# A change to a kernel

A Trainium2 kernel in Tile for eight cores. Each change is traced through the code before it is run; then its result is given, and at the end why.

## The inputs

From the reference program:

~~~python
kernel_name = 'mk_perceiver_d1_seqx_r4_db39cf'
~~~

The reference program's inputs, by name, type and shape, before any split over the cores:

~~~text
x: bfloat16 [1, 256, 1024]
ctx_4096: bfloat16 [1, 4096, 1024]
L0_xattn_Wq: bfloat16 [1024, 4096]
L0_xattn_Wk: bfloat16 [1024, 512]
L0_xattn_Wv: bfloat16 [1024, 512]
L0_xattn_Wo: bfloat16 [4096, 1024]
L0_attn_qkv_w: bfloat16 [12288, 1024]
L0_attn_out_w: bfloat16 [1024, 4096]
L0_attn_gate_w: bfloat16 [4096, 1024]
L0_attn_norm_w: bfloat16 [4096]
L0_ffn_A: bfloat16 [4, 16, 1024]
L0_ffn_B: bfloat16 [4, 1024, 16]
L0_ffn_Wr: bfloat16 [4, 1024]
~~~

## The kernel

This version passes the check below.

~~~python
import math
import numpy as np
import ml_dtypes
import concourse.bass as bass
from concourse import mybir
BF = mybir.dt.bfloat16
F32 = mybir.dt.float32
ACT = mybir.ActivationFunctionType
ALU = mybir.AluOpType
CORES = ("core_a", "core_b", "hbm")
def input_shard_spec():
    return {
        "ctx_4096": (None, CORES, None),
        "L0_xattn_Wq": (None, CORES),
        "L0_xattn_Wo": (CORES, None),
        "L0_attn_qkv_w": (CORES, None),
        "L0_attn_out_w": (None, CORES),
        "L0_attn_gate_w": (CORES, None),
        "L0_attn_norm_w": (CORES,),
    }
def _decay_table():
    H = 32
    base = 1.0 / 2.0 ** (8.0 / H)
    factor = 1.0 - 1 / (32 - 1 + 1e-05) + 1e-05
    slope = base ** (np.arange(H) + 1.0) * factor
    f = np.arange(256)
    diff = f[None, :] - np.arange(128)[:, None]
    d = 0.125 * np.where(diff >= 0, np.exp(-slope[:, None, None] * np.maximum(diff, 0)), 0.0)
    d = d.reshape(8, 4, 128, 2, 128).transpose(0, 2, 3, 1, 4).reshape(8, 128, 1024)
    return np.ascontiguousarray(d).astype(ml_dtypes.bfloat16)
def kernel(tc, ins, outs):
    nc = tc.nc
    x = ins["x"][0]
    ctx = ins["ctx_4096"][0]
    Wq, Wk, Wv, Wo = (ins["L0_xattn_" + n] for n in ("Wq", "Wk", "Wv", "Wo"))
    qkv_w, out_w, gate_w, norm_w = (ins["L0_attn_" + n] for n in ("qkv_w", "out_w", "gate_w", "norm_w"))
    A, B, Wr = (ins["L0_ffn_" + n] for n in ("A", "B", "Wr"))
    out = outs[0][0]
    cbf = np.zeros((128, 256), np.float32)
    cbf[:, :128] = np.eye(128)
    cbf[:, 128:] = 1.0
    cst_bf = nc.inline_tensor(cbf.astype(ml_dtypes.bfloat16), name="cst_bf")
    a = np.arange(128)
    cst_m = nc.inline_tensor(((a[:, None] % 16 == a[None, :] % 16) * 0.125).astype(np.float32), name="cst_m")
    cst_d = nc.inline_tensor(_decay_table(), name="cst_d")
    from contextlib import ExitStack
    with ExitStack() as es:
        E = es.enter_context
        pool = E(tc.sbuf_pool(name="main", bufs=1))
        pp = E(tc.sbuf_pool(name="pt", bufs=8))
        sm = E(tc.sbuf_pool(name="small", bufs=1))
        phase = ExitStack()
        bank = [phase.enter_context(tc.psum_pool(name="pa", bufs=8))]
        def T(name, shape, dt=BF, p=None, tag=None):
            return (p or pool).tile(shape, dt, name=name, tag=tag or name)
        def PT():
            return bank[0].tile([128, 1024], BF, name="t", tag="t")
        def PF():
            return bank[0].tile([128, 512], F32, name="t", tag="t")
        E(tc.manual_schedule(engines={mybir.EngineType.PE, mybir.EngineType.Activation, mybir.EngineType.DVE, mybir.EngineType.Pool}))
        pid = nc.gpsimd.partition_id()
        cb = T("cb", [128, 256])
        xs = T("xs", [128, 2, 1024], tag="xs")
        cx = T("cx", [128, 4, 1024])
        wk = T("wk", [128, 8, 512])
        wv = T("wv", [128, 8, 512])
        wkg = T("wkg", [128, 8, 128])
        wvg = T("wvg", [128, 8, 128])
        wq = T("wq", [128, 8, 512])
        wo = T("wo", [128, 4, 1024])
        X = [None if j in (0, 1, 3, 4) else T("X%d" % j, [128, 64, 32]) for j in range(8)]
        ow = T("ow", [128, 8, 512])
        nw = T("nw", [128, 4])
        dt_ = T("dt", [128, 2, 4, 128])
        mm = T("mm", [128, 128], F32)
        aw = T("aw", [72, 1024])
        bnat = T("bnat", [128, 8, 64])
        xown = [T("xown%d" % t, [128, 128]) for t in range(2)]
        cr = ctx.rearrange("(p k) c -> p k c", k=4)
        wkr = Wk.rearrange("(k p) n -> p k n", p=128)
        wvr = Wv.rearrange("(k p) n -> p k n", p=128)
        nc.sync.dma_start(out=cx[:, 0, :], in_=cr[:, 0, :])
        nc.scalar.dma_start(out=cb[:], in_=cst_bf[:, :])
        nc.sync.dma_start(out=cx[:, 1, :], in_=cr[:, 1, :])
        nc.scalar.dma_start(out=cx[:, 2, :], in_=cr[:, 2, :])
        nc.sync.dma_start(out=cx[:, 3, :], in_=cr[:, 3, :])
        for i in range(4):
            (nc.scalar, nc.sync)[i % 2].dma_start(out=wk[:, 2 * i : 2 * i + 2, :], in_=wkr[:, 2 * i : 2 * i + 2, :])
        nc.sync.dma_start(out=xs[:], in_=x.rearrange("(t p) c -> p t c", t=2))
        for i in range(2):
            nc.sync.dma_start(out=wv[:, 4 * i : 4 * i + 4, :], in_=wvr[:, 4 * i : 4 * i + 4, :])
        nc.sync.dma_start(out=wq[:], in_=Wq.rearrange("(k p) n -> p k n", p=128))
        warm = sm.tile([128, 1], F32, name="warm")
        nc.vector.memset(warm[:], 0.0)
        wz = T("wz", [128, 512], tag="oS")
        nc.vector.memset(wz[:], 0.0)
        f = PF()
        for _ in range(6):
            nc.tensor.matmul(f[:], lhsT=wz[:, 0:128], rhs=wz[:], start=True, stop=True)
        nc.scalar.activation(out=warm[:], in_=warm[:], func=ACT.Exp)
        g = pid // 2
        gs = nc.gpsimd.snap(g * 128)
        nc.gpsimd.tensor_copy(out=wkg[:], in_=wk[:, :, bass.ds(gs, 128)])
        JS = (2, 0, 1, 3, 4, 5, 6, 7)
        SYNC = mybir.DependencyInfo(mybir.DependencyClass.Sync, mybir.DependencyReason.DATA)
        def late(o, i, after, eng=nc.sync):
            d = eng.dma_start(out=o, in_=i)
            tc.add_manual_dep(d.ins, after.ins.name, SYNC, reason="bulk loads behind the exchanges of K and V")
        def load_x(j, after):
            for J in range(4):
                c = 128 * j + 32 * J
                late(X[j][32 * J : 32 * J + 32, 0:48, :], qkv_w[:, c : c + 32].rearrange("(B a) e -> a B e", a=32), after)
        def loads_after_k(after):
            late(wo[:], Wo.rearrange("(h p) n -> p h n", p=128), after)
            load_x(2, after)
        def loads_after_v(after):
            pid_sp = nc.sync.partition_id()
            late(aw[0:64, :], A.rearrange("e r c -> (e r) c"), after)
            late(aw[64:68, :], Wr[:, :], after)
            late(aw[68:72, :], Wr[:, :], after)
            for j in JS[1:]:
                load_x(j, after)
            for t in range(2):
                late(xown[t][:], x[bass.ds(pid_sp * 16 + 128 * t, 16), :].rearrange("p (j n) -> j p n", j=8), after)
            late(mm[:], cst_m[:, :], after)
            for j in JS:
                for J in range(4):
                    c = 128 * j + 32 * J
                    late(X[j][32 * J : 32 * J + 32, 48:64, :], gate_w[:, c : c + 32].rearrange("(B a) e -> a B e", a=32), after)
            with nc.allow_non_contiguous_dma(reason="512 gains"):
                late(nw[:], norm_w.rearrange("(h p) -> p h", p=128), after)
            late(dt_[:].rearrange("p k h f -> p (k h f)"), cst_d[bass.ds(pid_sp, 1), :, :].rearrange("o p f -> p (o f)"), after)
            owr = out_w.rearrange("(k p) n -> p k n", p=128)
            for k in range(4):
                late(ow[:, 2 * k : 2 * k + 2, :], owr[:, 2 * k : 2 * k + 2, :], after)
            for e in range(4):
                late(bnat[:, :, e * 16 : e * 16 + 16], B[e].rearrange("(k p) r -> p k r", p=128), after)
        ident = cb[:, 0:128]
        ones = cb[:, 128:256]
        mhalf = T("mhalf", [128, 1], F32, sm)
        nc.gpsimd.memset(mhalf[:], -0.5)
        kb = T("kb", [128, 8, 512])
        vb = T("vb", [128, 8, 4, 128])
        kr = T("kr", [128, 8, 512])
        vr = T("vr", [128, 8, 512])
        pair = lambda name, shape, dt=BF, tag=None: [T("%s%d" % (name, t), shape, dt, tag=tag and "%s%d" % (tag, t)) for t in range(2)]
        y1 = pair("y1_", [128, 8, 128], tag="y")
        y1r = pair("y1r", [128, 8, 128])
        ho = pair("ho", [128, 8, 16])
        hT = pair("hT", [128, 8, 8, 16])
        y2 = pair("y2_", [128, 8, 128], tag="y")
        y2r = pair("y2r", [128, 8, 128])
        ss = pair("ss", [128, 8], F32)
        ssr = pair("ssr", [128, 8], F32)
        ex = pair("ex", [128, 72], F32)
        exr = pair("exr", [16, 8, 72], F32)
        fo = pair("fo", [128, 128])
        far = [T("far%d" % k, [128, 8 if k == 0 else 4, 128]) for k in range(3)]
        cc = E(
            tc.collective(
                replica_groups=[list(range(8))],
                shared_outs=[kr[:], vr[:]] + [b[t][:] for b in (y1r, hT, y2r, ssr, exr) for t in range(2)] + [f[:] for f in far],
                sems=15,
            )
        )
        def xchg(k, dst, src, **kw):
            inc = cc.remote_dma_broadcast_einops(dst, src, remote_sem=cc.sems[k], **kw)
            cc.wait_inc(cc.sems[k], inc, acquire=[dst])
        def ln_stats(src, n):
            st = sm.tile([128, 2, 6], F32, name="st%d" % n)
            mv = sm.tile([128, 2], F32, name="mv%d" % n)
            rs = sm.tile([128, 1], F32, name="rs%d" % n)
            for h in range(2):
                nc.vector.bn_stats(out=st[:, h, :], in_=src[:, h * 512 : h * 512 + 512])
            nc.vector.bn_aggr(out=mv[:], in_=st[:].rearrange("p a b -> p (a b)"))
            nc.vector.tensor_scalar(out=rs[:], in0=mv[:, 1:2], scalar1=1e-5, scalar2=None, op0=ALU.add)
            nc.gpsimd.tensor_tensor(out=rs[:], in0=rs[:], in1=mhalf[:], op=ALU.pow)
            return mv, rs
        def ln_apply(src, dst, mv, rs):
            nc.vector.tensor_scalar(out=dst, in0=src, scalar1=mv[:, 0:1], scalar2=rs[:], op0=ALU.subtract, op1=ALU.mult)
        xn = T("xn", [128, 2, 1024], tag="xn")
        xT = T("xT", [128, 8, 2, 128], tag="xT")
        cT = T("cT", [128, 8, 4, 128], tag="cT")
        for k in range(4):
            tp = PT()
            for j in range(8):
                nc.tensor.transpose(tp[:, j * 128 : j * 128 + 128], cx[:, k, j * 128 : j * 128 + 128], ident)
            (nc.scalar.copy if k % 2 else nc.vector.tensor_copy)(out=cT[:, :, k, :], in_=tp[:].rearrange("p (j n) -> p j n", j=8))
        ln = [ln_stats(xs[:, t, :], t) for t in range(2)]
        nc.gpsimd.tensor_copy(out=wvg[:], in_=wv[:, :, bass.ds(gs, 128)])
        ks = [PF() for _ in range(4)]
        def k_mm(gi, j):
            nc.tensor.matmul(ks[gi][:], lhsT=wk[:, j, gi * 128 : gi * 128 + 128], rhs=cT[:, j].rearrange("p k n -> p (k n)"), start=j == 0, stop=j == 7)
        for j in range(4):
            for gi in range(4):
                k_mm(gi, j)
        for gi in range(4):
            for j in range(4, 8):
                k_mm(gi, j)
            nc.vector.tensor_copy(out=kb[:, 2 * gi, :], in_=ks[gi][:])
            nc.scalar.copy(out=kb[:, 2 * gi + 1, :], in_=ks[gi][:])
        xchg(0, kr[:], kb[:], rearrange="R p S f -> S p R f")
        loads_after_k(cc.last_trigger)
        for t in range(2):
            ln_apply(xs[:, t, :], xn[:, t, :], *ln[t])
        vb2 = vb[:].rearrange("p (g u) k d -> p g u k d", u=2)
        def v_rows(k):
            f = PF()
            for j in range(8):
                nc.tensor.matmul(f[:], lhsT=cT[:, j, k, :], rhs=wv[:, j, :], start=j == 0, stop=j == 7)
            fv = f[:].rearrange("p (g d) -> p g d", g=4)
            nc.vector.tensor_copy(out=vb2[:, :, 0, k, :], in_=fv)
            nc.scalar.copy(out=vb2[:, :, 1, k, :], in_=fv)
        for k in range(3):
            v_rows(k)
        for t in range(2):
            tp = PT()
            for j in range(8):
                nc.tensor.transpose(tp[:, j * 128 : j * 128 + 128], xn[:, t, j * 128 : j * 128 + 128], ident)
            (nc.scalar.copy if t % 2 else nc.vector.tensor_copy)(out=xT[:, :, t, :], in_=tp[:].rearrange("p (j n) -> p j n", j=8))
        v_rows(3)
        xchg(1, vr[:], vb[:].rearrange("p s k d -> p s (k d)"), rearrange="R p S f -> S p R f")
        X01 = T("X01", [128, 2, 64, 32], tag="vb")
        X[0:2] = [X01[:, j] for j in range(2)]
        X34 = T("X34", [128, 2, 64, 32], tag="wq")
        X[3:5] = [X34[:, j] for j in range(2)]
        v_sent = cc.last_trigger
        loads_after_v(v_sent)
        qT = T("qT", [128, 2, 4, 128])
        for u in range(2):
            f = PF()
            for h in range(2):
                for j in range(8):
                    nc.tensor.matmul(f[:, h * 256 : h * 256 + 256], lhsT=wq[:, j, (2 * u + h) * 128 : (2 * u + h) * 128 + 128], rhs=xT[:, j].rearrange("p t n -> p (t n)"), start=j == 0, stop=j == 7)
            (nc.scalar.copy, nc.vector.tensor_copy)[u](out=qT[:, :, 2 * u : 2 * u + 2, :].rearrange("p t h n -> p h t n"), in_=f[:].rearrange("p (h t n) -> p h t n", h=2, t=2))
        kl = T("kl", [128, 256])
        vl = T("vl", [128, 256])
        f = PF()
        for j in range(8):
            nc.tensor.matmul(f[:, 0:256], lhsT=wkg[:, j, :], rhs=xT[:, j].rearrange("p t n -> p (t n)"), start=j == 0, stop=j == 7)
        nc.vector.tensor_copy(out=kl[:], in_=f[:, 0:256])
        f = PF()
        for t in range(2):
            for j in range(8):
                nc.tensor.matmul(f[:, t * 128 : t * 128 + 128], lhsT=xT[:, j, t, :], rhs=wvg[:, j, :], start=j == 0, stop=j == 7)
        nc.vector.tensor_copy(out=vl[:], in_=f[:, 0:256])
        ktiles = [(kl, kl[:, t * 128 : t * 128 + 128], vl[:, t * 128 : t * 128 + 128]) for t in range(2)]
        for k in range(4):
            for r in range(8):
                ktiles.append((kr, kr[:, r, k * 128 : k * 128 + 128], vr[:, r, k * 128 : k * 128 + 128]))
        NK = len(ktiles)
        scale = 1.0 / math.sqrt(128.0)
        phase.close()
        phase = ExitStack()
        po = E(tc.psum_pool(name="po", bufs=1, side="right", reuse_waits="tile"))
        bank[0] = E(tc.psum_pool(name="pm", bufs=1, side="right", reuse_waits="tile"))
        ps = phase.enter_context(tc.psum_pool(name="ps", bufs=3, reuse_waits="tile"))
        o = [PF(), po.tile([128, 512], F32, name="o1")]
        pts = []
        acc = pair("acc", [128, 3, 1024])
        NP = NK // 2
        GROUPS = ((nc.vector, (0, 3, 4, 6, 7)), (nc.vector, (9, 10, 12, 13, 15)), (nc.gpsimd, (1, 2, 5, 8, 11, 14)))
        def scores(n):
            t, i = divmod(n, NP)
            s = ps.tile([128, 1024], F32, name="s", tag="s")
            for u in range(2):
                nc.tensor.matmul(s[:, u * 512 : u * 512 + 512], lhsT=ktiles[2 * i + u][1], rhs=qT[:, t].rearrange("p h n -> p (h n)"), start=True, stop=True)
            p = pp.tile([128, 1024], BF, name="p", tag="p")
            nc.scalar.activation(out=p[:], in_=s[:], func=ACT.Exp, scale=scale)
            pts.append(p)
        def sums(n):
            t, i = divmod(n, NP)
            for k, (eng, members) in enumerate(GROUPS):
                if i in members[1:]:
                    first = i == members[1]
                    eng.tensor_add(out=acc[t][:, k, :], in0=pts[t * NP + members[0]][:] if first else acc[t][:, k, :], in1=pts[n][:])
        def av(n):
            t, i = divmod(n, NP)
            for u in range(2):
                nc.tensor.matmul(o[t][:], lhsT=ktiles[2 * i + u][2], rhs=pts[n][:, u * 512 : u * 512 + 512], start=i == 0 and u == 0, stop=i == NP - 1 and u == 1)
        wT = [T("wT%d" % k, [128, 2, 2048], tag=g) for k, g in enumerate(("cx", "cT", "wk", "wv"))]
        def w_cols(j, n0, n1):
            return wT[j // 2][:, j % 2, n0:n1]
        TRANSPOSES = [(j, k) for j in JS for k in range(3)] + [(j, 3) for j in JS]
        nblk = 0
        def blocks(n):
            nonlocal nblk
            for j, k in TRANSPOSES[nblk : nblk + n]:
                nc.vector.transpose(w_cols(j, 512 * k, 512 * k + 512), X[j][:, 16 * k : 16 * k + 16, :].rearrange("p b e -> p (b e)"))
            nblk += n
        def o_block(h, cp):
            tp = PT()
            for j in range(8):
                nc.tensor.transpose(tp[:, j * 128 : j * 128 + 128], ow[:, j, h * 128 : h * 128 + 128], ident)
            cp(out=owT[:, h, :], in_=tp[:])
        ENG = (mybir.EngineType.PE, mybir.EngineType.Activation, mybir.EngineType.DVE, mybir.EngineType.Pool, mybir.EngineType.SP)
        def in_range(sums, n):
            ok = sm.tile([128, 4], F32, name="ok%d" % n)
            okb = sm.tile([128, 1], BF, name="okb%d" % n)
            nc.vector.tensor_scalar(out=ok[:], in0=sums, scalar1=1e-18, scalar2=None, op0=ALU.is_ge)
            nc.vector.scalar_tensor_tensor(out=ok[:], in0=sums, scalar=1e18, in1=ok[:], op0=ALU.is_le, op1=ALU.mult)
            nc.vector.tensor_reduce(out=okb[:], in_=ok[:], axis=mybir.AxisListType.X, op=ALU.min)
            return okb
        def exact(q, dst):
            mx = pp.tile([128, 1024], BF, name="p", tag="p")[:, 0:512]
            sd = T("sd", [128, 3, 512], F32, tag="acc0")
            mb = T("mb", [128, 512], F32, tag="xs")
            mq8 = sm.tile([128, 4], BF, name="mq8", tag="mq8")
            def each(body):
                for t in range(2):
                    body(kl[:, t * 128 : t * 128 + 128], vl[:, t * 128 : t * 128 + 128])
                with tc.For_i(0, 4096, 128) as i:
                    body(kr[:].rearrange("p r f -> p (r f)")[:, bass.ds(i, 128)], vr[:].rearrange("p r f -> p (r f)")[:, bass.ds(i, 128)])
            def score(kap):
                f = PF()
                nc.tensor.matmul(f[:], lhsT=kap, rhs=q, start=True, stop=True)
                return f
            def pass_max(kap, vap):
                nc.vector.tensor_max(out=mx, in0=score(kap)[:], in1=mx)
            def pass_sum(kap, vap):
                nc.vector.tensor_sub(out=sd[:, 0, :], in0=score(kap)[:], in1=mb[:])
                p = pp.tile([128, 1024], BF, name="p", tag="p")
                nc.scalar.activation(out=p[:, 0:512], in_=sd[:, 0, :], func=ACT.Exp, scale=scale)
                for n, w in ((1, vap), (2, ones)):
                    f = PF()
                    nc.tensor.matmul(f[:], lhsT=w, rhs=p[:, 0:512], start=True, stop=True)
                    nc.vector.tensor_add(out=sd[:, n, :], in0=f[:], in1=sd[:, n, :])
            nc.vector.memset(mx, -3.0e38)
            each(pass_max)
            tp = PT()
            for c in range(4):
                nc.tensor.transpose(tp[:, c * 128 : c * 128 + 128], mx[:, c * 128 : c * 128 + 128], ident)
            nc.vector.tensor_reduce(out=mq8[:], in_=tp[:, 0:512].rearrange("p (c k) -> p c k", c=4), axis=mybir.AxisListType.X, op=ALU.max)
            f = PF()
            for c in range(4):
                nc.tensor.matmul(f[:, c * 128 : c * 128 + 128], lhsT=mq8[:, c : c + 1].to_broadcast([128, 128]), rhs=ident, start=True, stop=True)
            nc.vector.tensor_copy(out=mb[:], in_=f[:])
            nc.vector.memset(sd[:, 1:3, :], 0.0)
            each(pass_sum)
            nc.vector.reciprocal(out=sd[:, 2, :], in_=sd[:, 2, :])
            nc.vector.tensor_mul(out=dst, in0=sd[:, 1, :], in1=sd[:, 2, :])
        oS = pair("oS", [128, 512])
        oT = pair("oT", [128, 4, 128])
        rl = [sm.tile([128, 4], F32, name="rl%d" % t) for t in range(2)]
        rb = [sm.tile([128, 4], BF, name="rb%d" % t) for t in range(2)]
        def row_sums(t):
            l = PF()
            srcs = [acc[t][:, k, :] for k in range(3)] + [pts[t * NP + NP - 1][:]]
            for n, src in enumerate(srcs):
                for c in range(8):
                    nc.tensor.matmul(l[:, n * 8 + c : n * 8 + c + 1], lhsT=src[:, c * 128 : c * 128 + 128], rhs=ones[:, 0:1], start=True, stop=True)
            nc.vector.tensor_reduce(out=rl[t][:], in_=l[:, 0:32].rearrange("p (n h) -> p h n", h=4), axis=mybir.AxisListType.X, op=ALU.add)
            with nc.allow_low_precision("weights in bf16"):
                nc.vector.reciprocal(out=rb[t][:], in_=rl[t][:])
            okb[t] = in_range(rl[t][:], t)
        def normalise(t):
            R = PF()
            for h in range(4):
                nc.tensor.matmul(R[:, h * 128 : h * 128 + 128], lhsT=rb[t][:, h : h + 1].to_broadcast([128, 128]), rhs=ident, start=True, stop=True)
            nc.vector.tensor_mul(out=oT[t][:].rearrange("p h n -> p (h n)"), in0=R[:], in1=oS[t][:])
        def guard(t):
            fine = nc.values_load(cnt[t][0:1, 0:1], engines=ENG, min_val=0, max_val=128)
            with tc.If(fine != 128):
                exact(qT[:, t].rearrange("p h n -> p (h n)"), oT[t][:].rearrange("p h n -> p (h n)"))
        def project(lhs, w, y, u, cp):
            cps = cp if isinstance(cp, tuple) else (cp,)
            n = 512 // len(cps)
            for k, c in enumerate(cps):
                f = PF()
                a = u * 512 + k * n
                for h in range(4):
                    nc.tensor.matmul(f[:, 0:n], lhsT=lhs[:, h, :], rhs=w[:, h, a : a + n], start=h == 0, stop=h == 3)
                c(out=y[:, a // 128 : (a + n) // 128, :].rearrange("p j n -> p (j n)"), in_=f[:, 0:n])
        def send_rows(k, y, yr):
            xchg(k, yr[:], y[:], rearrange="R (S p) j n -> S (j p) R n")
        epsr = sm.tile([128, 3], F32, name="epsr")
        nc.gpsimd.memset(epsr[:], 0.0)
        nc.gpsimd.memset(epsr[:, 1:2], 1e-5)
        class Stats:
            def __init__(self, n):
                self.st = sm.tile([128, 6], F32, name="bst%d" % n)
                self.mv = sm.tile([128, 3], F32, name="bmv%d" % n)
                self.mo = sm.tile([128, 3], F32, name="bmo%d" % n)
                self.va = sm.tile([128, 1], F32, name="bva%d" % n)
                self.rs = sm.tile([128, 1], F32, name="brs%d" % n)
                self.mean = self.mo[:, 0:1]
            def parts(self, src):
                mv = self.mv
                nc.vector.bn_stats(out=self.st[:], in_=src)
                nc.vector.bn_aggr(out=mv[:, 0:2], in_=self.st[:])
                nc.vector.scalar_tensor_tensor(out=mv[:, 1:2], in0=mv[:, 0:1], scalar=mv[:, 0:1], in1=mv[:, 1:2], op0=ALU.mult, op1=ALU.add)
                nc.vector.tensor_scalar(out=mv[:, 2:3], in0=mv[:, 0:1], scalar1=-1.0, scalar2=None, op0=ALU.mult)
            def join(self):
                f = PF()
                nc.tensor.matmul(f[:, 0:3], lhsT=mm[:], rhs=epsr[:], start=True, stop=False)
                nc.tensor.matmul(f[:, 0:3], lhsT=mm[:], rhs=self.mv[:], start=False, stop=True)
                nc.vector.tensor_copy(out=self.mo[:], in_=f[:, 0:3])
                nc.vector.scalar_tensor_tensor(out=self.va[:], in0=self.mo[:, 0:1], scalar=self.mo[:, 2:3], in1=self.mo[:, 1:2], op0=ALU.mult, op1=ALU.add)
                nc.gpsimd.tensor_tensor(out=self.rs[:], in0=self.va[:], in1=mhalf[:], op=ALU.pow)
        def sum_sources(yr, extra=None):
            f = PF()
            for r in range(8):
                nc.tensor.matmul(f[:, 0:128], lhsT=ident, rhs=yr[:, r, :], start=r == 0, stop=r == 7 and extra is None)
            if extra is not None:
                nc.tensor.matmul(f[:, 0:128], lhsT=ident, rhs=extra, start=False, stop=True)
            return f
        x1 = pair("x1_", [128, 128], F32)
        h1 = pair("h1_", [128, 128])
        st1 = [Stats(1 + t) for t in range(2)]
        def residual1(t):
            f = sum_sources(y1r[t], xown[t][:])
            nc.vector.tensor_copy(out=x1[t][:], in_=f[:, 0:128])
            st1[t].parts(x1[t][:])
        def rows_norm(t):
            nc.vector.tensor_scalar(out=h1[t][:], in0=x1[t][:], scalar1=st1[t].mean, scalar2=st1[t].rs[:], op0=ALU.subtract, op1=ALU.mult)
        def rows_out(t):
            tp = PT()
            nc.tensor.transpose(tp[:, 0:128], h1[t][:], ident)
            nc.vector.tensor_copy(out=ho[t][:].rearrange("c j p -> c (j p)"), in_=tp[:, 0:128])
            xchg(4 + t, hT[t][:].rearrange("c r j p -> c r (j p)"), ho[t][:].rearrange("c j p -> c (j p)"), repeat="R c f -> S c R f")
        awm = sm.tile([72, 1], F32, name="awm")
        okb = [None, None]
        cnt = [sm.tile([1, 1], mybir.dt.int32, name="cnt%d" % t) for t in range(2)]
        def flag(t):
            f = PF()
            nc.tensor.matmul(f[0:1, 0:1], lhsT=okb[t][:], rhs=ones[:, 0:1], start=True, stop=True)
            nc.vector.tensor_copy(out=cnt[t][:], in_=f[0:1, 0:1])
        HOOKS = {
            19: lambda: nc.scalar.copy(out=oS[0][:], in_=o[0][:]),
            21: lambda: row_sums(0),
            22: lambda: normalise(0),
            23: lambda: flag(0),
            25: lambda: (guard(0), project(oT[0], wo, y1[0], 0, nc.vector.tensor_copy)),
            26: lambda: (project(oT[0], wo, y1[0], 1, nc.vector.tensor_copy), send_rows(2, y1[0], y1r[0])),
            29: lambda: residual1(0),
            31: lambda: st1[0].join(),
            33: lambda: rows_norm(0),
        }
        def center_a():
            nc.vector.tensor_reduce(out=awm[:], in_=aw[:], axis=mybir.AxisListType.X, op=ALU.add)
            nc.vector.tensor_scalar(out=awm[:], in0=awm[:], scalar1=1.0 / 1024, scalar2=None, op0=ALU.mult)
            nc.vector.tensor_scalar(out=aw[:], in0=aw[:], scalar1=awm[:], scalar2=None, op0=ALU.subtract)
        HOOKS[12] = center_a
        BLOCKS = {0: 1, 1: 1, 2: 1} | {n: 1 for n in range(6, 19)} | {n: 1 for n in (19, 20, 25, 26, 27, 28, 30, 32)} | {33: 2}
        for n in range(2 * NP):
            if n in HOOKS:
                HOOKS[n]()
            scores(n)
            if n >= 2:
                av(n - 2)
            if n >= 2:
                sums(n - 2)
            blocks(BLOCKS.get(n, 0))
        sums(2 * NP - 2)
        sums(2 * NP - 1)
        av(2 * NP - 2)
        av(2 * NP - 1)
        phase.close()
        phase = E(ExitStack())
        bank[0] = phase.enter_context(tc.psum_pool(name="pc", bufs=6, reuse_waits="tile"))
        CP = (nc.vector.tensor_copy, nc.scalar.copy)
        hc = T("hc", [128, 2, 8, 128], tag="xn")
        vs = T("vs", [128, 2, 512], tag="wkg")
        gt = pair("gt", [128, 4, 128])
        GT = T("GT", [128, 2, 4, 128], tag="wvg")
        sq = pair("sq", [128, 4, 128], tag="oS")
        qk = T("qk", [128, 2, 4, 2, 128], tag="xT")
        sT = T("sT", [128, 3, 4, 128], tag="acc0")
        nwh = sm.tile([128, 4], F32, name="nwh")
        def proj(t, n0, dst):
            for j in range(8):
                nc.tensor.matmul(dst, lhsT=w_cols(j, n0, n0 + 128), rhs=hT[t][:, :, j, :], start=j == 0, stop=j == 7)
        th = [T("th%d" % i, [128, 512], F32, tag=g) for i, g in enumerate(("wkt", "xs"))]
        turn = [0]
        def silu2(dst, f):
            h = th[turn[0] % 2]
            turn[0] += 1
            nc.scalar.activation(out=h[:], in_=f[:], func=ACT.Tanh, scale=0.5)
            nc.vector.scalar_tensor_tensor(out=dst, in0=h[:], scalar=1.0, in1=f[:], op0=ALU.add, op1=ALU.mult)
        def qk_head(t, h, s):
            for k in range(2):
                c = (h % 2 * 2 + k) * 128
                proj(t, 384 * h + 128 * k, s[:, c : c + 128])
            if h % 2:
                silu2(qk[:, t, h - 1 : h + 1].rearrange("p h k n -> p (h k n)"), s)
        def qk_proj(t, u):
            s = PF()
            for h in (2 * u, 2 * u + 1):
                qk_head(t, h, s)
        def v_proj(t):
            nc.gpsimd.tensor_copy(out=hc[:, t, 4:8, :].rearrange("c j (r i) -> c j r i", r=8), in_=hT[t][:, :, 4:8, :].rearrange("c r j i -> c j r i"))
            nc.vector.tensor_copy(out=hc[:, t, 0:4, :].rearrange("c j (r i) -> c j r i", r=8), in_=hT[t][:, :, 0:4, :].rearrange("c r j i -> c j r i"))
        def v_mm(t):
            f = PF()
            for j in range(8):
                nc.tensor.matmul(f[:], lhsT=hc[:, t, j, :], rhs=w_cols(j, 0, 1536).rearrange("c (h k n) -> c h k n", h=4, k=3)[:, :, 2, :], start=j == 0, stop=j == 7)
            silu2(vs[:, t, :], f)
        gps = [None, None]
        def gates_mm(t, u):
            if u == 0:
                gps[t] = PF()
            for h in (2 * u, 2 * u + 1):
                proj(t, 1536 + 128 * h, gps[t][:, h * 128 : h * 128 + 128])
        def gates(t):
            nc.scalar.activation(out=gt[t][:].rearrange("p h n -> p (h n)"), in_=gps[t][:], func=ACT.Tanh, scale=0.5)
            nc.vector.scalar_tensor_tensor(out=gt[t][:], in0=gt[t][:], scalar=1.0, in1=nwh[:].unsqueeze(2).to_broadcast([128, 4, 128]), op0=ALU.add, op1=ALU.mult)
        def decayed(t, tk):
            f = PF()
            for h in range(4):
                nc.tensor.matmul(f[:, h * 128 : h * 128 + 128], lhsT=qk[:, tk, h, 1, :], rhs=qk[:, t, h, 0, :], start=True, stop=True)
            nc.vector.tensor_mul(out=sT[:, t + tk].rearrange("p h n -> p (h n)"), in0=f[:], in1=dt_[:, t - tk].rearrange("p h n -> p (h n)"))
        def mix(t):
            f = PF()
            for h in range(4):
                for tk in range(t + 1):
                    nc.tensor.matmul(f[:, h * 128 : h * 128 + 128], lhsT=vs[:, tk, h * 128 : h * 128 + 128], rhs=sT[:, t + tk, h, :], start=tk == 0, stop=tk == t)
            nc.vector.tensor_mul(out=GT[:, t].rearrange("p h n -> p (h n)"), in0=f[:], in1=gt[t][:].rearrange("p h n -> p (h n)"))
            nc.scalar.activation(out=sq[t][:].rearrange("p h n -> p (h n)"), in_=f[:], func=ACT.Square)
        def send_ss(t):
            f = PF()
            for h in range(4):
                nc.tensor.matmul(f[:, 0:1], lhsT=sq[t][:, h, :], rhs=ones[:, 0:1], start=h == 0, stop=h == 3)
            nc.vector.tensor_copy(out=ss[t][:], in_=f[:, 0:1].to_broadcast([128, 8]))
            xchg(6 + t, ssr[t][:], ss[t][:], rearrange="R (S p) j -> S (j p) R")
        awT = T("awT", [128, 8, 72])
        w2 = T("w2", [128, 4, 72])
        bT = T("bT", [64, 8, 128])
        def a_transposed():
            tp = PT()
            for j in range(8):
                nc.tensor.transpose(tp[:, j * 72 : j * 72 + 72], aw[:, j * 128 : j * 128 + 128], ident[0:72, 0:72])
            nc.vector.tensor_copy(out=awT[:].rearrange("p j n -> p (j n)"), in_=tp[:, 0 : 8 * 72])
            nc.vector.tensor_scalar(out=awT[:, :, 68:72], in0=awT[:, :, 68:72], scalar1=0.5, scalar2=None, op0=ALU.mult)
        def out_a():
            f = PF()
            for h in range(4):
                for j in range(8):
                    nc.tensor.matmul(f[:, h * 72 : h * 72 + 72], lhsT=ow[:, j, h * 128 : h * 128 + 128], rhs=awT[:, j, :], start=j == 0, stop=j == 7)
            nc.vector.tensor_copy(out=w2[:].rearrange("p h n -> p (h n)"), in_=f[:, 0 : 4 * 72])
        def b_transposed():
            tp = PT()
            for j in range(8):
                nc.tensor.transpose(tp[0:64, j * 128 : j * 128 + 128], bnat[:, j, :], ident)
            nc.scalar.mul(out=bT[:].rearrange("p j n -> p (j n)"), in_=tp[0:64, :], mul=4.0)
        def send_ext(t):
            f = PF()
            for h in range(4):
                nc.tensor.matmul(f[:, 0:72], lhsT=GT[:, t, h, :], rhs=w2[:, h, :], start=h == 0, stop=h == 3)
            nc.vector.tensor_copy(out=ex[t][:], in_=f[:, 0:72])
            xchg(10 + t, exr[t][:], ex[t][:], rearrange="R (S p) n -> S p R n")
        sd1 = [sm.tile([16, 1], F32, name="sd1%d" % t) for t in range(2)]
        xa = pair("xa", [16, 72], F32)
        def own_a(t):
            f = PF()
            for j in range(8):
                nc.tensor.matmul(f[0:16, 0:72], lhsT=ho[t][:, j, :], rhs=awT[:, j, :], start=j == 0, stop=j == 7)
            nc.vector.tensor_mul(out=sd1[t][:], in0=st1[t].va[0:16, :], in1=st1[t].rs[0:16, :])
            nc.vector.tensor_scalar(out=xa[t][:], in0=f[0:16, 0:72], scalar1=sd1[t][:], scalar2=None, op0=ALU.mult)
        rv = [sm.tile([128, 1], F32, name="rv%d" % t) for t in range(2)]
        x2 = pair("x2_", [128, 128], F32)
        st2 = [Stats(3 + t) for t in range(2)]
        z = [sm.tile([16, 76], F32, name="z%d" % t) for t in range(2)]
        ya = [sm.tile([16, 72], F32, name="ya%d" % t) for t in range(2)]
        top = [sm.tile([16, 8], F32, name="top%d" % t) for t in range(2)]
        gd = [sm.tile([16, 4], F32, name="gd%d" % t) for t in range(2)]
        mk = [sm.tile([16, 4], F32, name="mk%d" % t) for t in range(2)]
        mq = [sm.tile([16, 64], F32, name="mq%d" % t) for t in range(2)]
        ge = [sm.tile([16, 4], F32, name="ge%d" % t) for t in range(2)]
        gm = [sm.tile([16, 64], BF, name="gm%d" % t) for t in range(2)]
        Z = [sm.tile([64, 240], BF, name="Z%d" % t) for t in range(2)]
        for t in range(2):
            nc.gpsimd.memset(z[t][:, 72:76], -3.0e38)
            nc.gpsimd.memset(Z[t][:], 0.0)
        def inv_rms(t):
            nc.vector.tensor_reduce(out=rv[t][:], in_=ssr[t][:], axis=mybir.AxisListType.X, op=ALU.add)
            nc.vector.tensor_scalar(out=rv[t][:], in0=rv[t][:], scalar1=1.0 / 4096, scalar2=1e-5, op0=ALU.mult, op1=ALU.add)
            nc.gpsimd.tensor_tensor(out=rv[t][:], in0=rv[t][:], in1=mhalf[:], op=ALU.pow)
        def residual2(t):
            f = sum_sources(y2r[t])
            nc.vector.scalar_tensor_tensor(out=x2[t][:], in0=f[:, 0:128], scalar=rv[t][:], in1=x1[t][:], op0=ALU.mult, op1=ALU.add)
            st2[t].parts(x2[t][:])
        def ext_sum(t):
            nc.vector.tensor_reduce(out=ya[t][:], in_=exr[t][:].rearrange("p r n -> p n r"), axis=mybir.AxisListType.X, op=ALU.add)
        def logits(t):
            nc.vector.scalar_tensor_tensor(out=z[t][:, 0:72], in0=ya[t][:], scalar=rv[t][0:16, :], in1=xa[t][:], op0=ALU.mult, op1=ALU.add)
            nc.vector.max(out=top[t][:], in_=z[t][:, 68:76])
            nc.vector.tensor_scalar(out=gd[t][:], in0=z[t][:, 64:68], scalar1=top[t][:, 0:1], scalar2=top[t][:, 1:2], op0=ALU.subtract, op1=ALU.subtract)
            nc.vector.tensor_scalar(out=mk[t][:], in0=z[t][:, 68:72], scalar1=top[t][:, 1:2], scalar2=0.5, op0=ALU.is_ge, op1=ALU.mult)
            nc.vector.tensor_mul(out=mq[t][:].rearrange("p (e r) -> p e r", e=4), in0=z[t][:, 0:64].rearrange("p (e r) -> p e r", e=4), in1=mk[t][:].unsqueeze(2).to_broadcast([16, 4, 16]))
        def experts_gate(t):
            rs2 = st2[t].rs
            nc.scalar.activation(out=gd[t][:], in_=gd[t][:], func=ACT.Tanh, scale=rs2[0:16, :])
            nc.vector.tensor_scalar(out=ge[t][:], in0=gd[t][:], scalar1=1.0, scalar2=rs2[0:16, :], op0=ALU.add, op1=ALU.mult)
            nc.vector.tensor_mul(out=gm[t][:].rearrange("p (e r) -> p e r", e=4), in0=mq[t][:].rearrange("p (e r) -> p e r", e=4), in1=ge[t][:].unsqueeze(2).to_broadcast([16, 4, 16]))
        def experts_place(t):
            tp = PT()
            nc.tensor.transpose(tp[0:64, 0:16], gm[t][:], ident[0:16, 0:16])
            nc.vector.tensor_copy(out=Z[t][:, 112:128], in_=tp[0:64, 0:16])
        def rows_final(t):
            f = PF()
            for j in range(8):
                nc.tensor.matmul(f[:, 0:128], lhsT=Z[t][:, (7 - j) * 16 : (7 - j) * 16 + 128], rhs=bT[:, j, :], start=j == 0, stop=j == 7)
            nc.vector.tensor_add(out=fo[t][:], in0=f[:, 0:128], in1=x2[t][:])
            if t == 0:
                xchg(12, far[0][:], fo[t][:], repeat="R (j p) n -> S (R p) j n", sizes={"p": 16})
                nc.sync.dma_start(out=out[0:128, :], in_=far[0][:].rearrange("p j n -> p (j n)"))
                return
            for u in range(2):
                xchg(13 + u, far[1 + u][:], fo[t][64 * u : 64 * u + 64], repeat="R (j p) n -> S (R p) j n", sizes={"p": 16})
            for u in range(2):
                nc.sync.dma_start(out=out[128:256, 512 * u : 512 * u + 512], in_=far[1 + u][:].rearrange("p j n -> p (j n)"))
        owT = T("owT", [128, 4, 1024], tag="kb")
        nc.scalar.copy(out=oS[1][:], in_=o[1][:])
        rows_out(0)
        row_sums(1)
        o_block(0, CP[1])
        normalise(1)
        flag(1)
        o_block(1, CP[1])
        guard(1)
        project(oT[1], wo, y1[1], 0, CP[0])
        project(oT[1], wo, y1[1], 1, CP)
        send_rows(3, y1[1], y1r[1])
        nc.vector.tensor_scalar(out=nwh[:], in0=nw[:], scalar1=0.5, scalar2=None, op0=ALU.mult)
        v_proj(0)
        qk_proj(0, 0)
        blocks(28 - nblk)
        v_mm(0)
        a_transposed()
        residual1(1)
        qk_proj(0, 1)
        blocks(2)
        o_block(2, CP[1])
        st1[1].join()
        o_block(3, CP[1])
        decayed(0, 0)
        rows_norm(1)
        blocks(2)
        gates_mm(0, 0)
        rows_out(1)
        gates_mm(0, 1)
        gates(0)
        out_a()
        mix(0)
        own_a(0)
        project(GT[:, 0], owT, y2[0], 0, CP[0])
        send_ss(0)
        send_ext(0)
        project(GT[:, 0], owT, y2[0], 1, CP[1])
        send_rows(8, y2[0], y2r[0])
        v_proj(1)
        qk_proj(1, 0)
        inv_rms(0)
        qk_proj(1, 1)
        ext_sum(0)
        v_mm(1)
        residual2(0)
        decayed(1, 0)
        decayed(1, 1)
        gates_mm(1, 0)
        st2[0].join()
        logits(0)
        gates_mm(1, 1)
        gates(1)
        own_a(1)
        experts_gate(0)
        mix(1)
        b_transposed()
        send_ext(1)
        project(GT[:, 1], owT, y2[1], 0, CP[1])
        send_ss(1)
        project(GT[:, 1], owT, y2[1], 1, CP)
        send_rows(9, y2[1], y2r[1])
        experts_place(0)
        rows_final(0)
        inv_rms(1)
        ext_sum(1)
        residual2(1)
        st2[1].join()
        logits(1)
        experts_gate(1)
        experts_place(1)
        rows_final(1)
~~~

## The check

Each version is built for the chip and then run in the instruction-level simulator with its race detector on. The run must end, and the outputs must be finite and agree with the reference within bounds. A version can fail by a data race, a semaphore race, a deadlock, NaN or inf, wrong values, a read of memory that it has not written, or a refusal by the build. The simulator fills memory that was never written with NaN and refuses most reads of bytes that still belong to an earlier tile. Tile gives a tile its slot at its first write; tiles of one tag take their slots in the order in which the code first writes them, while other ready work may be reordered; a deadlock over slots is found when the kernel is built.

## Change 1, to the kernel above

~~~diff
--- before.py
+++ after.py
@@ -255,11 +255,14 @@
         po = E(tc.psum_pool(name="po", bufs=1, side="right", reuse_waits="tile"))
         bank[0] = E(tc.psum_pool(name="pm", bufs=1, side="right", reuse_waits="tile"))
         ps = phase.enter_context(tc.psum_pool(name="ps", bufs=3, reuse_waits="tile"))
-        o = [PF(), po.tile([128, 512], F32, name="o1")]
+        o = [PF(), po.tile([128, 512], F32, name="o1", tag="o1")]
         pts = []
         acc = pair("acc", [128, 3, 1024])
         NP = NK // 2
-        GROUPS = ((nc.vector, (0, 3, 4, 6, 7)), (nc.vector, (9, 10, 12, 13, 15)), (nc.gpsimd, (1, 2, 5, 8, 11, 14)))
+        GROUPS = (
+            ((nc.vector, (0, 3, 5, 7)), (nc.vector, (9, 11, 13, 15)), (nc.gpsimd, (1, 2, 4, 6, 8, 10, 12, 14))),
+            ((nc.vector, (0, 3, 5, 7)), (nc.vector, (8, 9, 11, 13, 15)), (nc.gpsimd, (1, 2, 4, 6, 10, 12, 14))),
+        )
         def scores(n):
             t, i = divmod(n, NP)
             s = ps.tile([128, 1024], F32, name="s", tag="s")
@@ -270,7 +273,7 @@
             pts.append(p)
         def sums(n):
             t, i = divmod(n, NP)
-            for k, (eng, members) in enumerate(GROUPS):
+            for k, (eng, members) in enumerate(GROUPS[t]):
                 if i in members[1:]:
                     first = i == members[1]
                     eng.tensor_add(out=acc[t][:, k, :], in0=pts[t * NP + members[0]][:] if first else acc[t][:, k, :], in1=pts[n][:])
@@ -441,7 +444,7 @@
             nc.vector.tensor_scalar(out=awm[:], in0=awm[:], scalar1=1.0 / 1024, scalar2=None, op0=ALU.mult)
             nc.vector.tensor_scalar(out=aw[:], in0=aw[:], scalar1=awm[:], scalar2=None, op0=ALU.subtract)
         HOOKS[12] = center_a
-        BLOCKS = {0: 1, 1: 1, 2: 1} | {n: 1 for n in range(6, 19)} | {n: 1 for n in (19, 20, 25, 26, 27, 28, 30, 32)} | {33: 2}
+        BLOCKS = {n: 1 for n in (0, 1, 2, *range(6, 35))} | {19: 2, 20: 2, 21: 0, 22: 0, 24: 0, 29: 0, 31: 0, 33: 0}
         for n in range(2 * NP):
             if n in HOOKS:
                 HOOKS[n]()
@@ -481,12 +484,15 @@
             for k in range(2):
                 c = (h % 2 * 2 + k) * 128
                 proj(t, 384 * h + 128 * k, s[:, c : c + 128])
-            if h % 2:
-                silu2(qk[:, t, h - 1 : h + 1].rearrange("p h k n -> p (h k n)"), s)
-        def qk_proj(t, u):
-            s = PF()
+        def qk_mm(t, u, s=None):
+            s = s or PF()
             for h in (2 * u, 2 * u + 1):
                 qk_head(t, h, s)
+            return s
+        def qk_act(t, u, s):
+            silu2(qk[:, t, 2 * u : 2 * u + 2].rearrange("p h k n -> p (h k n)"), s)
+        def qk_proj(t, u):
+            qk_act(t, u, qk_mm(t, u))
         def v_proj(t):
             nc.gpsimd.tensor_copy(out=hc[:, t, 4:8, :].rearrange("c j (r i) -> c j r i", r=8), in_=hT[t][:, :, 4:8, :].rearrange("c r j i -> c j r i"))
             nc.vector.tensor_copy(out=hc[:, t, 0:4, :].rearrange("c j (r i) -> c j r i", r=8), in_=hT[t][:, :, 0:4, :].rearrange("c r j i -> c j r i"))
@@ -617,25 +623,25 @@
         normalise(1)
         flag(1)
         o_block(1, CP[1])
+        s0 = qk_mm(0, 0, po.tile([128, 512], F32, name="s0", tag="o1"))
         guard(1)
+        blocks(2)
         project(oT[1], wo, y1[1], 0, CP[0])
         project(oT[1], wo, y1[1], 1, CP)
         send_rows(3, y1[1], y1r[1])
         nc.vector.tensor_scalar(out=nwh[:], in0=nw[:], scalar1=0.5, scalar2=None, op0=ALU.mult)
         v_proj(0)
-        qk_proj(0, 0)
-        blocks(28 - nblk)
+        qk_act(0, 0, s0)
+        blocks(32 - nblk)
+        qk_proj(0, 1)
         v_mm(0)
         a_transposed()
         residual1(1)
-        qk_proj(0, 1)
-        blocks(2)
         o_block(2, CP[1])
         st1[1].join()
         o_block(3, CP[1])
         decayed(0, 0)
         rows_norm(1)
-        blocks(2)
         gates_mm(0, 0)
         rows_out(1)
         gates_mm(0, 1)
~~~

### Trace

1. The hunks, in order.
 - `o[1]` gets the explicit tag "o1" in `po` (bufs=1).
 - `GROUPS` becomes one table per row half t, and `sums` indexes `GROUPS[t]`; this touches `acc[t]`, the `pts` tiles (tag "p", 8 slots), DVE and Pool.
 - `BLOCKS` gets a new schedule for the DVE transposes into `wT`.
 - `qk_proj` is split into `qk_mm` (PE, optional PSUM tile) and `qk_act` (ACT and DVE).
 - The tail puts a tile `s0` on tag "o1" of `po`, runs `qk_mm(0, 0, ...)` before `guard(1)`, adds `blocks(2)` after it, replaces the later block calls by `blocks(32 - nblk)`, and puts `qk_proj(0, 1)` before `v_mm(0)`.

2. Coverage of the sums. `ktiles` holds 2 + 32 = 34 entries, so NP = 17 and i runs 0 to 16. For t=0 the groups are {0,3,5,7}, {9,11,13,15} and {1,2,4,6,8,10,12,14}: 4+4+8 = 16, each of 0..15 once. For t=1 they are {0,3,5,7}, {8,9,11,13,15} and {1,2,4,6,10,12,14}: 4+5+7 = 16, again each once. Index 16 is added by `pts[t * NP + NP - 1]` in `row_sums`. No term is lost or doubled.

3. Is each `acc` plane written before it is read? The first add of a group takes `pts[t * NP + members[0]]` as in0 and never reads `acc`. First writes for t=0: plane 0 at i=3, plane 1 at i=11, plane 2 at i=2. For t=1: i=3, i=9 and i=2. `row_sums` reads all three planes afterwards: hook 21 comes after `sums(15)`, emitted at trip 17, and `row_sums(1)` comes after `sums(33)`. All planes are filled.

4. Do the eight "p" slots stall in a cycle? `scores(n)` needs any one of the eight slots free; here it is enough that the tiles up to n-8 have their last readers emitted before it. A first member is held longest: tile 0 until `sums(3)` (trip 5), tile 9 until `sums(11)` (trip 13), tile 17 until `sums(20)` (trip 22), tile 25 until `sums(26)` (trip 28). The scores eight tiles on, 8, 17, 25 and 33, are all emitted later. Tile 16 is read by hook 21, before `scores(24)`. Pool has more adds, but its queue needs only tiles already issued. No cycle forms; a slower Pool only delays ACT.

5. Numerical effect: for t=0 the Pool chain grows from 6 to 8 members with bf16 stores, two extra roundings in one partial row sum; for t=1 it grows from 6 to 7, one extra. The operands stay SBUF bf16 on Pool, so the PSUM ban on that engine is not touched. The added relative error is a fraction of a percent.

6. Count of blocks. `TRANSPOSES` has 24 entries for k=0..2, then 8 for k=3, so 32. In the new table: 0, 1, 2 give 3; 6..18 give 13 (16); 19 and 20 give 2 each (20); 23, 25, 26, 27, 28, 30 and 32 give one each (27). Key 34 is never reached, since `range(2 * NP)` ends at 33. So `nblk` = 27 at loop end. Then `blocks(2)` makes 29 and `blocks(32 - nblk)` issues 3, ending at 32. No block is skipped or repeated.

7. Does the early `qk_mm(0, 0)` read written `wT` columns? h=0 and 1 give n0 = 0, 128, 384 and 512, so columns 0..639 for all j, in k=0 and k=1 blocks. The first 24 entries cover every j with k=0, 1, 2, and 27 are done. `qk_proj(0, 1)` reads up to 768 + 384 + 128 + 127 = 1407, and `v_mm` up to 1535, also covered. `gates_mm` needs 1536 and up, and follows the 32nd block. Closed for all of them.

8. Gate blocks inside the loop: the 25th entry now comes at trip 28. It reads `X[j][:, 48:64]`, filled by `late` loads emitted much earlier in `loads_after_v`, which depend on the V trigger. DVE may wait on a load; the load waits on nothing in the loop.

9. The `s0` tile. Tag "o1" has one slot; the earlier holder is `o[1]`, whose last write is `av(2 * NP - 1)` and whose only reader is `nc.scalar.copy(out=oS[1][:], in_=o[1][:])`, first in the tail. PE's first write to `s0` waits for that ACT copy, which depends only on earlier PE work. `po` was entered through `E`, so `phase.close()` leaves it open. Its bank is separate from `pc`: 1 + 1 + 6 = 8 banks. Each `proj` opens with start at j==0 and closes at j==7 before the next opens; as the Trainium skill's PSUM page says, a starting matmul clears bits, not data, so finished columns survive.

10. Does `s = s or PF()` misfire? A tile object is passed; nothing printed gives it a false or raising truth value. The default for an object is true. With None, `PF()` is taken as before.

11. The remote dependency: `qk_mm(0, 0)` reads `hT[0]`, received by the exchange in `rows_out(0)`, emitted before it with `cc.wait_inc(..., acquire=[dst])`. So PE waits for all cores. Could a core withhold its send while waiting here? Its transpose, copy and trigger precede this matmul in every queue, and do not depend on it. The wait ends on every core.

12. `s0` stays live across `guard(1)`. `exact` uses `bank[0]` ("t" in `pc`), "p", "acc0" and "xs"; it has no "o1" tile. `qk_act` reads `s0` afterwards: Tanh on ACT to `th[0]`, then a DVE op with only one PSUM input, which the Trainium skill's PSUM page permits. The destination `qk[:, 0, 0:2]` equals the old `h - 1 : h + 1` at h=1.

13. Tag order: `th[1]` (tag "xs") is first written at `qk_proj(0, 1)`, after `mb` in `guard(1)`; `sT` follows `sd` on "acc0". The turns give th[0], th[1], th[0], each reader issued before its rewrite. In the "t" pool of six, the moved PSUM tiles each have readers issued soon after, so no slot waits on a later instruction. `decayed(0, 0)` still follows both qk halves.

14. Weighing: nothing found leads to a failure. The riskiest new access is the early matmul into `s0`, closed on the PSUM side by the preceding copy out of `o[1]`, on the weight side by 27 ≥ 24 blocks, and on the activation side by the `acquire` of `hT[0]`. What remains is the builder's treatment of a PSUM tile live across the conditional. The forecast is a pass.

Verdict before the run: it passes the check (chance of passing: 88 in 100).

### Result

The version passed the check.

## Why change 1 passed

A near version deadlocked:

~~~text
concourse.bass_interp.DeadlockException: Deadlock detected!
Tile t_1232 (needed by I-1226, BassTileConditionalBlock from kernel.py::366) is waiting for a slot of tag 't' (without tag= or offset=, a tile's tag is its name) of pool 'pc' (bufs=6); only 1 of that tag's slots is held (by t_1179), but this control-flow block can't start until as many are free as its body uses.
If the tiles on a line above must be live at the same time, raise bufs= for their tag or give some of them another tag.
Core 0, ins I-1313, InstStreamTranspose from kernel.py::292 deadlocked waiting for instruction I-1226, BassTileConditionalBlock from kernel.py::366 to start in instruction I-1313
[cut]
~~~

From that version to this one:

~~~diff
--- before.py
+++ after.py
@@ -256,5 +256,5 @@
         bank[0] = E(tc.psum_pool(name="pm", bufs=1, side="right", reuse_waits="tile"))
         ps = phase.enter_context(tc.psum_pool(name="ps", bufs=3, reuse_waits="tile"))
-        o = [PF(), po.tile([128, 512], F32, name="o1")]
+        o = [PF(), po.tile([128, 512], F32, name="o1", tag="o1")]
         pts = []
         acc = pair("acc", [128, 3, 1024])
@@ -485,6 +485,6 @@
                 c = (h % 2 * 2 + k) * 128
                 proj(t, 384 * h + 128 * k, s[:, c : c + 128])
-        def qk_mm(t, u):
-            s = PF()
+        def qk_mm(t, u, s=None):
+            s = s or PF()
             for h in (2 * u, 2 * u + 1):
                 qk_head(t, h, s)
@@ -624,5 +624,5 @@
         flag(1)
         o_block(1, CP[1])
-        s0 = qk_mm(0, 0)
+        s0 = qk_mm(0, 0, po.tile([128, 512], F32, name="s0", tag="o1"))
         guard(1)
         blocks(2)
~~~

The most fragile place is `s0`: PE fills it before `guard(1)`, but its first readers, in `qk_act(0, 0, s0)`, are emitted after the guard. The rule that decides comes from the message: a control-flow block cannot start until as many slots of a tag are free as its body uses.

In the near version `s0 = qk_mm(0, 0)` took its tile from `PF()`, so it held one of the six "t" slots of pool `pc`. The body of the guard is `exact`, which takes its PSUM tiles from the same tag by `PF()` and `PT()`. The message reports one slot held, by t_1179 (`s0`, the only "t" tile of `pc` filled before the guard and read only after it), and block I-1226 unable to start; with one of six held, the body must be counted as needing all six. The release of `s0` lay behind the block and the block waited for that release. I-1313, an InstStreamTranspose (likely from `blocks(2)`, emitted right after the guard), waited for the block.

Here `po.tile([128, 512], F32, name="s0", tag="o1")` moves `s0` to `po`, a tag that `exact` never uses. That slot's earlier tile, `o[1]`, is released by `nc.scalar.copy(out=oS[1][:], in_=o[1][:])`, ahead of the guard. The added `tag="o1"` on `o[1]` is inert, since the message says the default tag is the name.

The trace in hindsight. The forecast was right. Step 12 decided it: `exact` uses `bank[0]`, "p", "acc0" and "xs" and "has no "o1" tile". Step 9 supplies the other half, the release of `o[1]` before the guard and the count of 1 + 1 + 6 = 8 banks. The list in step 12 leaves out the SBUF tag "mq8" that `exact` also uses, which does not change the outcome. Recounted: each half of `GROUPS` covers 16 indices, and the blocks run 27 + 2 + 3 = 32. Step 14 left open "the builder's treatment of a PSUM tile live across the conditional"; the pass settles it for a tile outside the body's tags, and the near run shows the opposite for `s0` inside them, where the body must be counted as needing all six slots. The trace did not state the slot rule itself. The pass settles nothing about a chip, where the version was not run.

To carry over. When a PSUM tile is made before a conditional block and read only after it, check whether the block's body takes tiles of the same tag, since the block waits for as many free slots as its body uses.
